# A change to a kernel

A Trainium2 kernel in Tile. Each change is traced through the code before it is run; then its result is given, and at the end why.

## The inputs

From the reference program:

~~~python
kernel_name = 'mk_seq_preln_d2_jaxref_r8_545c63'
~~~

The reference program's inputs, by name, type and shape:

~~~text
L0_attn_h_t: float32 [2, 1024, 128]
L0_attn_W_DQ: float32 [128, 32]
L0_attn_b_DQ: float32 [32]
L0_attn_W_UQ: float32 [32, 1024]
L0_attn_b_UQ: float32 [1024]
L0_attn_W_DKV: float32 [128, 32]
L0_attn_b_DKV: float32 [32]
L0_attn_W_UK: float32 [32, 1024]
L0_attn_b_UK: float32 [1024]
L0_attn_W_UV: float32 [32, 1024]
L0_attn_b_UV: float32 [1024]
L0_attn_W_QR: float32 [32, 256]
L0_attn_b_QR: float32 [256]
L0_attn_W_KR: float32 [128, 32]
L0_attn_b_KR: float32 [32]
L0_attn_W_O: float32 [1024, 128]
L0_attn_b_O: float32 [128]
L0_ffn_gate_w: float32 [8, 128]
L0_ffn_expert_gate: float32 [8, 352, 128]
L0_ffn_expert_up: float32 [8, 352, 128]
L0_ffn_expert_down: float32 [8, 128, 352]
L0_ffn_shared_gate: float32 [352, 128]
L0_ffn_shared_up: float32 [352, 128]
L0_ffn_shared_down: float32 [128, 352]
L1_attn_w_qkv: float32 [128, 384]
L1_attn_w_out: float32 [128, 128]
L1_ffn_Wr: float32 [128, 8]
L1_ffn_br: float32 [8]
L1_ffn_W1: float32 [8, 128, 128]
L1_ffn_b1: float32 [8, 128]
L1_ffn_W2: float32 [8, 128, 128]
L1_ffn_b2: float32 [8, 128]
~~~

## The kernel

This version passes the check below. Parts that the changes do not touch are left out, as marked.

~~~python
import math
from contextlib import ExitStack
from itertools import chain, islice, zip_longest
import ml_dtypes
import numpy as np
import concourse.bass as bass
import concourse.tile as tile
from concourse import mybir
from concourse.masks import make_identity
from concourse._compat import with_exitstack
F32 = mybir.dt.float32
BF16 = mybir.dt.bfloat16
I32 = mybir.dt.int32
AF = mybir.ActivationFunctionType
ALU = mybir.AluOpType
AX = mybir.AxisListType
PSUM = bass.MemoryType.PSUM
P = 128
B, S, D = 2, 1024, 128
NT = S // P
NTT = B * NT
NE = 8
LN_EPS = 1e-5
H0, DC, DR = 8, 32, 32
DA = DC + 1
QSCALE = 1.0 / math.sqrt(128 + DR)
FF = 352
FCH = ((0, 128), (128, 128), (256, 96))
WE = 2 * FF + 3 * D
NBLK = (2 * S + NE * (P - 1)) // P
H1, DH, NG = 16, 8, 4
SCALE1 = DH ** -0.5
MASKED = -(2.0 ** 100)
IN_ORDER = {mybir.EngineType.PE, mybir.EngineType.DVE, mybir.EngineType.Pool}
IN_ORDER.add(mybir.EngineType.SP)
ALL_IN_ORDER = IN_ORDER | {mybir.EngineType.Activation}
XB = 12
KP = 9 * DH
@with_exitstack
def two_layers(ctx: ExitStack, tc: tile.TileContext, a: dict, out: bass.AP):
    nc = tc.nc
    const = ctx.enter_context(tc.tile_pool(name="const", bufs=1))
    xt_pool = ctx.enter_context(tc.tile_pool(name="xt", bufs=2))
    small = ctx.enter_context(tc.tile_pool(name="small", bufs=3))
    ffn = ExitStack()
    w_ffn = ffn.enter_context(tc.tile_pool(name="w_ffn", bufs=1, side="right"))
    rt = ffn.enter_context(tc.tile_pool(name="rt", bufs=1, side="right"))
    x = const.tile([P, NTT, D], F32, name="x")
# ... lines 49 to 53 left out
    ident = const.tile([P, P], F32, name="ident")
    make_identity(nc, ident)
    identb = const.tile([P, P], BF16, name="identb")
    make_identity(nc, identb)
    mask_st = const.tile([P, P], BF16, name="mask_st")
# ... lines 59 to 63 left out
    mask_ts = const.tile([P, P], BF16, name="mask_ts")
# ... lines 65 to 69 left out
    mhalf = const.tile([P, NT], F32, name="mhalf")
    nc.gpsimd.memset(mhalf, -0.5)
    rev_i = const.tile([P, NE], I32, name="rev_i")
    nc.gpsimd.iota(rev_i, pattern=[[-1, NE]], base=NE, channel_multiplier=0)
    rev = const.tile([P, NE], F32, name="rev")
    nc.vector.tensor_copy(rev, rev_i)
    end_i = const.tile([P, 1], I32, name="end_i")
    nc.gpsimd.iota(end_i, pattern=[[0, 1]], base=NE * P, channel_multiplier=1)
    row_end = const.tile([P, 1], F32, name="row_end")
    nc.vector.tensor_copy(row_end, end_i)
    def load(name, shape, src):
        t = const.tile(shape, F32, name=name)
        nc.scalar.dma_start(t, src)
        return t
    w_lat = load("w_lat", [P, 160], a["w_lat"])
    b_q = load("b_q", [DC, 1], a["b_q"])
# ... lines 86 to 88 left out
    def layernorm_steps(b, bank, xt, keep=None, halves=(0, 1), fine=False, pool=False):
        stats = small.tile([P, NT, 6], F32, name="stats")
        mv = small.tile([P, NT, 2], F32, name="mv")
        rows = [4 * half + i for half in halves for i in range(4)]
        for n in rows:
            nc.vector.bn_stats(stats[:, n, :], x[:, b * NT + n, :])
            nc.vector.bn_aggr(mv[:, n, :], stats[:, n, :])
            if fine and n % 2:
                yield
        rstd = small.tile([P, len(rows)], F32, name="rstd")
        inverse = rsqrt_pool if pool else rsqrt_steps
        for _ in inverse(mv[:, rows[0] : rows[-1] + 1, 1], rstd, len(rows)):
            if fine:
                yield
        xns = []
        for m, n in enumerate(rows):
            if keep is None:
                xn = small.tile([P, D], F32, name="xn", bufs=4)
            else:
                xn = keep[:, n, 0:D]
            nc.vector.tensor_scalar(
                xn, x[:, b * NT + n, :], mv[:, n, 0:1], rstd[:, m : m + 1],
                ALU.subtract, ALU.mult,
            )
            xns.append(xn)
            if fine and n % 2:
                yield
        yield
        for h in range(len(halves)):
            tp = bank()
            for i in range(4):
                nc.tensor.transpose(tp[:, i * P : (i + 1) * P], xns[4 * h + i], ident)
            nc.scalar.copy(xt[:, h * 512 : (h + 1) * 512], tp)
            if fine:
                yield
        yield
    def rsqrt_steps(v, rstd, n):
        var = small.tile([P, n], F32, name="var")
        nc.vector.tensor_scalar(var, v, LN_EPS, None, ALU.add)
        half = small.tile([P, n], I32, name="vhalf")
# ... lines 129 to 132 left out
        fix = small.tile([P, n], F32, name="fix")
        for _ in range(4):
# ... lines 135 to 138 left out
    def rsqrt_pool(v, rstd, n):
        var = small.tile([P, n], F32, name="var")
        nc.gpsimd.tensor_scalar(var, v, LN_EPS, None, ALU.add)
        nc.gpsimd.tensor_tensor(rstd, var, mhalf[:, 0:n], ALU.pow)
        fix = small.tile([P, n], F32, name="fix")
        nc.gpsimd.tensor_tensor(fix, rstd, rstd, ALU.mult)
        nc.gpsimd.tensor_tensor(fix, fix, var, ALU.mult)
        nc.gpsimd.tensor_scalar(fix, fix, -0.5, 1.5, ALU.mult, ALU.add)
        nc.gpsimd.tensor_tensor(rstd, rstd, fix, ALU.mult)
        for _ in range(2):
            yield
    def spread(steps, n):
        for _ in steps:
            for _ in range(n):
                yield
    def top2_steps(s, n, low, found):
        for k in range(2):
            top = small.tile([P, n], F32, name=f"top{k}")
            nc.vector.tensor_reduce(top, s, AX.X, ALU.max)
            hot = small.tile([P, n, NE], F32, name=f"hot{k}")
# ... lines 159 to 162 left out
            at = small.tile([P, n], F32, name=f"at{k}")
# ... lines 164 to 168 left out
            if k == 0:
                yield
                rest = small.tile([P, n, NE], F32, name="rest")
                nc.vector.scalar_tensor_tensor(rest, hot, low, s, ALU.mult, ALU.add)
                s = rest
    def top2(s, n, low):
        found = []
        for _ in top2_steps(s, n, low, found):
            pass
        return found
    def after(n, steps, every=1):
        for _ in range(n):
            yield
        yield from spread(steps, every)
    def hurry(steps, n):
        for k, _ in enumerate(steps):
            if k % n == n - 1:
                yield
    def once(f, *args):
        f(*args)
        yield
    def beside(main, extras, ends=False):
        for _ in main:
            extras = [e for e in extras if next(e, e) is not e]
        while ends and extras:
            extras = [e for e in extras if next(e, e) is not e]
        return extras
    wall = w_ffn.tile([P, NE + 1, WE], F32, name="wall")
    xn_d = [tc.dram_tile([S, D], F32, name=f"xn{b}") for b in range(B)]
    ys_d = [tc.dram_tile([NBLK * P, D], F32, name=f"ys{b}") for b in range(B)]
    quot = ExitStack()
    u_pool = quot.enter_context(tc.tile_pool(name="u", bufs=2))
    w_vo = u_pool.tile([P, 2, D], F32, name="w_vo", bufs=1)
    late = []
    tri = rt.tile([P, P], BF16, name="tri")
# ... lines 204 to 208 left out
    onesq = rt.tile([P, P], BF16, name="onesq")
    nc.vector.memset(onesq, 1.0)
    before = rt.tile([P, NE, NE], F32, name="before")
# ... lines 212 to 216 left out
    def counted(name, shape, pattern, by_partition=0):
        t = rt.tile(shape, F32, name=name)
        i = rt.tile([P, P], I32, name="counted")
        n = 1
        for k in shape[1:]:
            n *= k
        nc.gpsimd.iota(i[:, 0:n], pattern=pattern, base=0, channel_multiplier=by_partition)
        nc.vector.tensor_copy(t if len(shape) == 2 else t.rearrange("p a b -> p (a b)"), i[:, 0:n])
        return t
    thr = counted("thr", [P, NE, NT], [[0, NE], [P, NT]])
    nth = counted("nth", [P, NBLK], [[1, NBLK]])
    col = counted("col", [P, P], [[1, P]])
    ids = counted("ids", [P, 2, NT], [[0, 2], [P, NT]], 1)
    PAD = 4
    cums = [rt.tile([P, PAD + NT, NE], BF16, name=f"cum{i}") for i in range(4)]
# ... lines 232 to 234 left out
    def route(b, bank, spare):
        xn = spare().rearrange("p (n d) -> p n d", d=D)
        xt = xt_pool.tile([P, S], F32, name="xt")
        yield from layernorm_steps(b, bank, xt, xn, fine=True, pool=True)
        nc.sync.dma_start(xn_d[b].rearrange("(n p) d -> p n d", p=P), xn)
        yield
        lg = bank()[:, 0 : NT * NE].rearrange("p (n e) -> p n e", e=NE)
        for n in range(NT):
            nc.tensor.matmul(
                lg[:, n, :], xt[:, n * P : (n + 1) * P], gate_w, start=True, stop=True
            )
        yield
        top = small.tile([P, NT], F32, name="lmax")
        nc.vector.tensor_reduce(top, lg, AX.X, ALU.max)
        pr = rt.tile([P, NT, NE], F32, name="probs", bufs=2)
# ... lines 250 to 254 left out
        tot = small.tile([P, NT], F32, name="tot")
# ... lines 256 to 260 left out
        for _ in top2_steps(pr, NT, -2.0, found):
            yield
        (v1, hot1, _), (v2, hot2, _) = found
# ... lines 264 to 282 left out
        t8 = rt.tile([P, NE, NT], F32, name="t8", bufs=2)
# ... lines 284 to 286 left out
        nb = rt.tile([P, NE], F32, name="nblk", bufs=2)
# ... lines 288 to 292 left out
        first = rt.tile([P, NE], F32, name="fblk", bufs=2)
        nc.vector.tensor_reduce(first, t8, AX.X, ALU.add)
        at = rt.tile([P, NT, NE], F32, name="place", bufs=2)
# ... lines 296 to 300 left out
        pf = rt.tile([P, 2, NT], F32, name="posf", bufs=2)
# ... lines 302 to 304 left out
        pos = const.tile([P, 2, NT], I32, name=f"pos{b}")
        nc.vector.tensor_copy(pos, pf)
        yield
        nc.vector.tensor_add(tot, v1, v2)
        nc.vector.tensor_scalar(tot, tot, 1e-20, None, ALU.add)
        nc.vector.reciprocal(tot, tot)
        v = rt.tile([P, 2, NT], F32, name="v", bufs=2)
# ... lines 312 to 315 left out
        for k, (by, op) in enumerate(((P - 1, ALU.bitwise_and), (7, ALU.logical_shift_right))):
            ti = rt.tile([P, 2, NT], I32, name=f"part{k}")
            nc.vector.tensor_scalar(ti, pos, by, None, op)
            tf = rt.tile([P, 2, NT], F32, name=f"partf{k}")
            nc.vector.tensor_copy(tf, ti)
            partf.append(tf)
        bc = [P, 2 * NT, NBLK]
        rb = rt.tile([P, 2 * NT, 2, NBLK], F32, name="rb")
        def flat2(t):
            return t.rearrange("p k n -> p (k n)")
        nc.vector.tensor_tensor(
            rb[:, :, 0, :], nth.unsqueeze(1).to_broadcast(bc),
# ... lines 328 to 337 left out
        of = rt.tile([P, 2, NBLK], F32, name="of", bufs=2)
        def one_hot(k):
            oh = spare().rearrange("p (n d) -> p n d", d=P)
            nc.vector.tensor_tensor(
                oh, col.unsqueeze(1).to_broadcast([P, NT, P]),
                partf[0][:, k, :].unsqueeze(2).to_broadcast([P, NT, P]), ALU.is_equal,
            )
            return oh
        yield
        ohs = [one_hot(0)]
# ... lines 348 to 350 left out
        for k in range(2):
            pi = bank()[:, 0 : 2 * NBLK]
            for n in range(NT):
                nc.tensor.matmul(
# ... lines 355 to 359 left out
            if k == 0:
                nc.vector.tensor_copy(o2, pi)
            else:
                nc.vector.tensor_tensor(o2, o2, pi, ALU.add)
        row = rt.tile([P, NBLK], I32, name=f"row{b}")
# ... lines 365 to 367 left out
        nc.vector.tensor_tensor(first, first, nb, ALU.add)
        bc = [P, NBLK, NE]
        gone = rt.tile(bc, F32, name="gone")
        nc.vector.tensor_tensor(
            gone, nth.unsqueeze(2).to_broadcast(bc), first.unsqueeze(1).to_broadcast(bc), ALU.is_ge
        )
        ef = rt.tile([P, NBLK], F32, name="ef", bufs=2)
        nc.vector.tensor_reduce(ef, gone, AX.X, ALU.add)
        nc.vector.tensor_scalar(ef, ef, float(NE - 1), float(WE), ALU.min, ALU.mult)
        base = rt.tile([P, NBLK], I32, name=f"base{b}")
        nc.vector.tensor_scalar(base, ef, float(WE), None, ALU.add)
        routed[b] = xt, pos, base, row, of[:, 1, :]
        yield
    xb_pool = ffn.enter_context(tc.tile_pool(name="xb", bufs=XB, side="right"))
    xbs, turns = {}, set()
    def get(b):
        row = routed[b][3]
        for j in range(NBLK):
            while j >= XB and (b, (j - XB) // 4) not in turns:
                yield
            xb = xb_pool.tile([P, D], F32, name="xb")
            nc.gpsimd.indirect_dma_start(
                out=xb, out_offset=None, in_=xn_d[b],
                in_offset=bass.IndirectOffsetOnAxis(ap=row[:, j : j + 1], axis=0),
                bounds_check=S - 1, oob_is_err=True,
            )
            xbs[b, j] = xb
            yield
    with ExitStack() as att:
        ps = att.enter_context(tc.tile_pool(name="ps", bufs=3, space=PSUM))
        pn = att.enter_context(tc.tile_pool(name="pn", bufs=1, space=PSUM))
        pu = att.enter_context(tc.tile_pool(name="pu", bufs=1, space=PSUM))
        wa = att.enter_context(tc.tile_pool(name="wa", bufs=1))
        lat = att.enter_context(tc.tile_pool(name="lat", bufs=2))
        q_pool = att.enter_context(tc.tile_pool(name="q", bufs=6))
        e0_pool = att.enter_context(tc.tile_pool(name="e0", bufs=10))
        s_pool = att.enter_context(tc.tile_pool(name="s", bufs=4))
        def bank0():
            return ps.tile([P, 512], F32, tag="ps", name="bank0")
        def spare0():
            t = e0_pool.tile([P, 2, 512], F32, tag="ex0", name="spare")
            return t.rearrange("p a b -> p (a b)")
        quot_bank = [lambda: pn.tile([P, 512], F32, tag="pn", name="y")]
        w_up = q_pool.tile([P, 3, H0, DA], F32, tag="q2", name="w_up")
        nc.scalar.dma_start(w_up, a["w_up"])
        w_o = q_pool.tile([P, H0, D], F32, tag="q2", name="w_o")
        nc.scalar.dma_start(w_o, a["w_o"].rearrange("(h d) e -> d h e", d=P))
        g = wa.tile([DA, H0, DC + DR], F32, name="g")
# ... lines 416 to 427 left out
        gc = wa.tile([DA, H0], F32, name="gc")
        gp = ps.tile([P, H0, DA], F32, tag="ps", name="gp")
# ... lines 430 to 435 left out
        vo = ps.tile([P, 2, D], F32, tag="ps", name="vo")
# ... lines 437 to 444 left out
        bv = q_pool.tile([P, H0, P], F32, tag="q2", name="bv")
        nc.vector.tensor_copy(bv, w_up[:, 2, :, DC : DC + 1].to_broadcast([P, H0, P]))
        bo = ps.tile([P, D], F32, tag="ps", name="bo")
# ... lines 448 to 451 left out
        b_all = wa.tile([P, D], F32, name="b_all")
        nc.vector.tensor_tensor(b_all, bo, b_o, ALU.add)
        onesb = wa.tile([P, P], BF16, name="onesb")
        nc.vector.memset(onesb, 1.0)
        ones32 = wa.tile([P, DC], F32, name="ones32")
        nc.vector.memset(ones32, 1.0)
        mps = [wa.tile([P, 4, 4, 64], BF16, name=f"mp{i}") for i in range(2)]
        for t in mps:
            nc.gpsimd.memset(t, 0.0)
        mrs = [wa.tile([P, 2, S], BF16, name=f"mr{i}") for i in range(2)]
        ctx_b, qs, last_rows = {}, {}, {}
        def prepare(b):
            xt = xt_pool.tile([P, S], F32, name="xt")
            xn = e0_pool.tile([P, NT, D], F32, tag="ex0", name="xn0")
            yield from layernorm_steps(b, bank0, xt, xn)
            cq = lat.tile([DA, S], F32, name="cq")
            nc.gpsimd.memset(cq[DC:DA, :], 1.0)
            key2 = lat.tile([P, S], F32, name="key2")
            pq = ps.tile([P, S], F32, tag="ps", name="pcq")
            pk = ps.tile([P, S], F32, tag="ps", name="pk")
            for i in range(2):
                cols = slice(512 * i, 512 * (i + 1))
                nc.tensor.matmul(
                    pq[:DC, cols], w_lat[:, 0:DC], xt[:, cols], start=True, stop=True
                )
            for i in range(2):
                cols = slice(512 * i, 512 * (i + 1))
                nc.tensor.matmul(
                    pk[:, cols], w_lat[:, DC:160], xt[:, cols], start=True, stop=True
                )
            nc.vector.tensor_scalar(cq[0:DC, :], pq[:DC, :], b_q, None, ALU.add)
            nc.vector.tensor_scalar(key2, pk, b_kr, None, ALU.add)
            yield
            val = lat.tile([P, NT, DC], F32, name="val")
            pv = ps.tile([P, NT, DC], F32, tag="ps", name="pv")
            for n in range(NT):
                nc.tensor.matmul(
                    pv[:, n, :], xt[:, n * P : (n + 1) * P], w_lat[:, DC : 2 * DC],
                    start=True, stop=True,
                )
# ... lines 492 to 494 left out
            cc = lat.tile([P, H0, NT], F32, name="cc")
            pc = ps.tile([P, NT, H0], F32, tag="ps", name="pc")
# ... lines 497 to 507 left out
        def queries(i):
# ... lines 509 to 511 left out
            for pr in range(2):
                pq = ps.tile([P, S], F32, tag="ps", name="pq")
# ... lines 514 to 519 left out
                q2 = q_pool.tile([P, S], F32, tag="q2", name="q2")
# ... lines 521 to 523 left out
        def maxima0(i):
            b, hg = divmod(i, 2)
            _, key2, _, cc = ctx_b[b]
            mx2 = small.tile([P, 4, NT, 2], F32, name="mx2a", bufs=2)
            rows = None
            for st in range(NT):
                for c in range(2):
                    for pr in range(2):
                        sc = ps.tile([P, 2, 512], F32, tag="ps", name="sc")
# ... lines 533 to 542 left out
                        yield
                    if rows and c:
                        rows()
                        rows = None
                if st % 4 == 3:
                    half = st // 4
                    sts = slice(4 * half, 4 * half + 4)
                    m4 = small.tile([P, 4, 4], F32, name="m4", bufs=2)
# ... lines 551 to 557 left out
                    for k in range(3):
                        nc.vector.tensor_copy(mp[:, :, :, k], m4)
                        if k < 2:
                            r = small.tile([P, 4, 4], F32, name=f"mq{k}", bufs=2)
                            nc.vector.tensor_tensor(r, m4, mp[:, :, :, k], ALU.subtract)
                            m4 = r
                    def rows(half=half, mp=mp):
                        pm = ps.tile([P, 2, 512], F32, tag="ps", name="pm")
                        for j in range(4):
                            for n in range(4):
                                nc.tensor.matmul(
                                    pm[
                                        64 * (j % 2) : 64 * (j % 2) + 64, j // 2,
                                        n * P : (n + 1) * P,
                                    ],
                                    mp[:, j, n, :], identb, start=True, stop=True,
                                )
                        nc.scalar.copy(mrs[i % 2][:, :, 512 * half : 512 * half + 512], pm)
            last_rows[i] = rows
        def attend0(i):
            b, hg = divmod(i, 2)
            _, key2, val, _ = ctx_b[b]
            mr = mrs[i % 2]
            def run():
                if late:
                    late.pop(0)()
            adder = nc.vector if i == 2 * B - 1 else nc.gpsimd
            for c in range(2):
                cols = slice(512 * c, 512 * (c + 1))
                ud = None
                sums = []
                for k in range(NT):
                    es = []
                    for pr in range(2):
                        sc = ps.tile([P, 2, 512], F32, tag="ps", name="sc")
# ... lines 593 to 604 left out
                        ex = e0_pool.tile([P, 2, 512], F32, name="ex0")
                        nc.scalar.activation(ex, sc, AF.Exp)
                        es.append(ex)
                        if k == 1:
                            t = s_pool.tile([P, 2, 512], F32, name="sum")
# ... lines 610 to 619 left out
                    if ud is None:
                        ud = pu.tile([P, 512], F32, tag="pu", name="ud")
                    def values(k=k, es=es, ud=ud):
                        for j in range(4):
                            nc.tensor.matmul(
                                ud[DC * j : DC * (j + 1), :], val[:, k, :],
                                es[j // 2][:, j % 2, :], start=(k == 0), stop=(k == NT - 1),
                            )
# ... lines 628 to 631 left out
                def end(c=c, ud=ud, sums=sums, es=es, values=values):
                    values()
                    us = u_pool.tile([P, 2, 512], F32, name="us", bufs=1)
                    nc.scalar.copy(us[:, 0, :], ud)
                    den = pn.tile([P, 512], F32, tag="pn", name="den")
# ... lines 637 to 643 left out
                    ot = u_pool.tile([P, 512], F32, name="ot0", bufs=1)
                    def divide(n):
                        cs = slice(n * P, (n + 1) * P)
                        rden = u_pool.tile([P, P], F32, name="rden")
                        nc.vector.reciprocal(rden, us[:, 1, cs])
                        nc.vector.tensor_tensor(ot[:, cs], us[:, 0, cs], rden, ALU.mult)
                    def add():
                        y = quot_bank[0]().rearrange("p (n d) -> p n d", d=D)
                        for n in range(4):
                            nc.tensor.matmul(
                                y[:, n, :], ot[:, n * P : (n + 1) * P], w_vo[:, hg, :],
                                start=True, stop=True,
                            )
                        n0 = b * NT + 4 * c
                        nc.vector.tensor_add(
                            x[:, n0 : n0 + 4, :], y, x[:, n0 : n0 + 4, :]
                        )
                    for n in range(4):
# ... lines 662 to 667 left out
        for _ in prepare(0):
            pass
        for _ in queries(0):
            pass
        n = 2 * B
        for i in range(n + 1):
# ... lines 674 to 678 left out
            if i == n:
                ahead = chain(hurry(route(0, bank0, spare0), 2), get(0))
            def more():
                if i == 1:
                    yield from prepare(1)
                if i + 1 < n:
                    yield from queries(i + 1)
            passes.append(spread(more(), 4))
            if i < n:
                with tc.manual_schedule(engines={mybir.EngineType.PE}):
                    for _ in zip_longest(*passes):
                        pass
            else:
                with tc.manual_schedule(engines=IN_ORDER):
                    for _ in zip_longest(*passes):
                        next(ahead, None)
    ma = ctx.enter_context(tc.tile_pool(name="ma", bufs=2, space=PSUM, reuse_waits="tile"))
    sa = ctx.enter_context(tc.tile_pool(name="sa", bufs=3, space=PSUM, reuse_waits="tile"))
    pu1 = ctx.enter_context(tc.tile_pool(name="pu1", bufs=1, space=PSUM, reuse_waits="tile"))
    def banks():
        return ma.tile([P, 2, 512], F32, tag="ma", name="banks")
    def bank1():
        return sa.tile([P, 512], F32, tag="sa", name="bank1")
    hid = ffn.enter_context(tc.tile_pool(name="hid", bufs=2, side="right", reuse_waits="tile"))
    sgp = ffn.enter_context(tc.tile_pool(name="sg", bufs=2, side="right", reuse_waits="tile"))
    blk = ffn.enter_context(tc.tile_pool(name="blk", bufs=2, side="right", reuse_waits="tile"))
    hds = [blk.tile([P, 3 * D], F32, name=f"hds{i}", bufs=1) for i in range(3)]
    for t in hds:
        nc.gpsimd.memset(t[:, FF:], 0.0)
    def shared(b):
        xt = routed[b][0]
        for gi in range(2):
            cols = slice(512 * gi, 512 * (gi + 1))
            n0 = b * NT + 4 * gi
            hd = hid.tile([P, 3, 512], F32, name="hd")
            for c, (f0, fn) in enumerate(FCH):
                gu = ma.tile([P, 2, 512], F32, tag="ma", name="gu")
                for s in range(2):
                    nc.tensor.matmul(
                        gu[:fn, s, :], wall[:, 0, FF * s + f0 : FF * s + f0 + fn],
                        xt[:, cols], start=True, stop=True,
                    )
                sl = sgp.tile([P, 512], F32, name="sl")
                nc.scalar.activation(sl[:fn], gu[:fn, 0, :], AF.Silu)
                nc.vector.tensor_mul(hd[:fn, c, :], sl[:fn], gu[:fn, 1, :])
                yield
            yield
            acc = bank1().rearrange("p (n d) -> p n d", d=D)
            for i in range(4):
                for c, (f0, fn) in enumerate(FCH):
                    c0 = 2 * FF + D * c
                    nc.tensor.matmul(
                        acc[:, i, :], hd[:fn, c, i * P : (i + 1) * P],
                        wall[:fn, 0, c0 : c0 + D], start=(c == 0), stop=(c == 2),
                    )
            nc.vector.tensor_add(x[:, n0 : n0 + 4, :], acc, x[:, n0 : n0 + 4, :])
    flat = wall.rearrange("p e w -> p (e w)")
    def blocks(b):
        _, _, base, row, weight = routed[b]
        back = ys_d[b].rearrange("(n p) d -> p n d", p=P)
        groups = [(j, min(4, NBLK - j)) for j in range(0, NBLK, 4)]
        xbts, e0s = {}, {}
        def turn(gi):
            j, m = groups[gi]
            tp = bank1()
            for i in range(m):
                nc.tensor.transpose(tp[:, i * P : (i + 1) * P], xbs[b, j + i], ident)
            xbt = blk.tile([P, 4 * P], F32, name="xbt")
            nc.scalar.copy(xbt[:, : m * P], tp[:, : m * P])
            xbts[gi] = xbt
            turns.add((b, gi))
        def up(j):
# ... lines 751 to 756 left out
            gu = ma.tile([P, 2, 512], F32, tag="ma", name="gub")
            for s in range(2):
                nc.tensor.matmul(
                    gu[:, s, 0:FF], xbts[j // 4][:, (j % 4) * P : (j % 4 + 1) * P],
                    flat[:, bass.ds(e0 + FF * s, FF)], start=True, stop=True,
                )
            sl = sgp.tile([P, FF], F32, name="slb")
# ... lines 764 to 766 left out
        def mid(j):
            ht = bank1()[:, 0 : 3 * P].rearrange("p (c n) -> p c n", n=P)
            for c in range(3):
                nc.tensor.transpose(
                    ht[:, c, :], hds[j % 3][:, c * P : (c + 1) * P], ident
                )
            h = blk.tile([P, 3, P], F32, name="hts")
            nc.scalar.copy(h, ht)
            hts[j] = h
        ybs = {}
        def down(j):
            gi = j // 4
            if gi not in ybs:
                ybs[gi] = blk.tile([P, 4, D], F32, name="yb")
            y = pu1.tile([P, D], F32, tag="pu1", name="yblk")
            for c, (f0, fn) in enumerate(FCH):
                nc.tensor.matmul(
                    y, hts[j][:fn, c, :],
                    flat[:fn, bass.ds(e0s[j] + (2 * FF + D * c), D)],
                    start=(c == 0), stop=(c == 2),
                )
            nc.vector.tensor_scalar(
                ybs[gi][:, j % 4, :], y, weight[:, j : j + 1], None, ALU.mult
            )
            j0, m = groups[gi]
            if j == j0 + m - 1:
                nc.sync.dma_start(back[:, j0 : j0 + m], ybs[gi][:, :m])
        turn(0)
        for j in range(NBLK + 2):
            if j < NBLK:
                if j % 4 == 2 and j // 4 + 1 < len(groups):
                    turn(j // 4 + 1)
                up(j)
            if 0 <= j - 1 < NBLK:
                mid(j - 1)
            if 0 <= j - 2:
                down(j - 2)
            yield
    def combine(b, half):
        pos = routed[b][1]
        for k in range(2):
            for n in range(4 * half, 4 * half + 4):
                nc.gpsimd.indirect_dma_start(
                    out=x[:, b * NT + n, :], out_offset=None, in_=ys_d[b],
                    in_offset=bass.IndirectOffsetOnAxis(ap=pos[:, k, n : n + 1], axis=0),
                    bounds_check=NBLK * P - 1, oob_is_err=True, compute_op=ALU.add,
                )
                yield
    def quotients():
        quot_bank[0] = bank1
        while late:
            late.pop(0)()
            if len(late) % 2 == 0:
                yield
    def spare1():
        return hid.tile([P, 3, 512], F32, tag="hd", name="spare")[:, 0:2].rearrange("p a b -> p (a b)")
    def experts():
        yield from blocks(0)
        passed.append("blocks")
        yield from shared(0)
        passed.append("shared")
        yield from shared(1)
        yield from blocks(1)
    passed = []
    def rows1():
        yield from hurry(route(1, bank1, spare1), 3)
        rows = get(1)
        while "blocks" not in passed:
            next(rows, None)
            yield
        for _ in range(2):
            next(rows, None)
            yield
        for half in range(2):
            for n, _ in enumerate(combine(0, half)):
                if n % 2:
                    next(rows, None)
                yield
            passed.append(half)
        yield from rows
    main = experts()
    extras = [ahead, quotients(), after(3, rows1())]
    with tc.manual_schedule(engines=ALL_IN_ORDER):
        extras = beside(islice(main, 8), extras)
    quot.close()
    early = ctx.enter_context(tc.tile_pool(name="early", bufs=1, reuse_waits="tile"))
    rope = ctx.enter_context(tc.tile_pool(name="rope", bufs=2, reuse_waits="tile"))
    qkp = [
        [early.tile([P, 4, S], BF16, name=f"{n}p{i}") for n in ("q", "k")] for i in range(3)
    ]
    WH, HV = 32, DH + 1
    vps = [early.tile([P, NT, H1 * HV + WH], F32, name=f"vp{b}") for b in range(B)]
    for t in vps:
        nc.gpsimd.memset(t, 1.0)
    ct = early.tile([P, S], F32, name="ct")
    nc.scalar.dma_start(ct, a["cos_t"])
    st_ = early.tile([P, S], F32, name="st")
    nc.scalar.dma_start(st_, a["sin_t"])
    ones1 = early.tile([1, P], F32, name="ones1")
    nc.vector.memset(ones1, 1.0)
    parts_d = [tc.dram_tile([2, 3, P, S], BF16, name=f"parts{b}") for b in range(B)]
    firsts = {}
    def heads(b, half, xt):
        cols = slice(512 * half, 512 * (half + 1))
        yield from layernorm_steps(b, bank1, xt[:, cols], None, (half,), True, b == 1)
        if half == 0:
            first = early.tile([P, P], F32, name=f"first{b}")
            nc.vector.tensor_copy(first, xt[:, 0:1].to_broadcast([P, P]))
            firsts[b] = first
        def turned(i):
            ta = rope.tile([P, 512], F32, name="ta")
            tb = rope.tile([P, 512], F32, name="tb")
            pab = banks()
            for k, w in enumerate((w_qkv, w_rot)):
                nc.tensor.matmul(
                    pab[:, k, :], w[:, D * i : D * (i + 1)], xt[:, cols],
                    start=True, stop=True,
                )
            yield
            nc.vector.tensor_tensor(ta, pab[:, 0, :], ct[:, cols], ALU.mult)
            nc.vector.tensor_tensor(tb, pab[:, 1, :], st_[:, cols], ALU.mult)
            eng, lag = (nc.gpsimd, 2) if b else (nc.vector, 1)
            eng.tensor_tensor(ta, ta, tb, ALU.add)
            for k in range(3):
                for _ in range(lag):
                    yield
                h = rope.tile([P, 512], BF16, name=f"qk{k}")
                nc.scalar.copy(h, ta)
                nc.sync.dma_start(parts_d[b][i, k, :, cols], h)
                if b == 0 and half == 1:
                    due.append(fetch(0, [(k, i)]))
                if k < 2:
                    yield
                    eng.tensor_tensor(ta, ta, h, ALU.subtract)
            yield
        due = []
        for _ in zip_longest(turned(0), chain([0], turned(1))):
            yield
            while len(due) > 2:
                next(due.pop(0))
        for f in due:
            yield
            next(f)
        if half:
            pv = banks().rearrange("p a (n d) -> p (a n) d", d=D)
            for n in range(NT):
                nc.tensor.matmul(
                    pv[:, n, :], xt[:, n * P : (n + 1) * P], w_qkv[:, 2 * D : 3 * D],
                    start=True, stop=True,
                )
            nc.scalar.copy(
                vps[b][:, :, 0 : H1 * HV].rearrange("p n (h d) -> p n h d", d=HV)[:, :, :, 0:DH],
                pv.rearrange("p n (h d) -> p n h d", d=DH),
            )
            yield
    def wait_for(what, steps):
        while what not in passed:
            yield
        yield from steps
    def fetch(i, whats=None):
        b, gr = divmod(i, NG)
        rows = slice(4 * DH * gr, 4 * DH * (gr + 1))
        for k, what in whats or [(k, what) for k in range(3) for what in range(2)]:
            for n in range(3):
                pair = 3 * k + n if what == 0 else 3 * n + k
                nc.sync.dma_start(
                    qkp[i % 3][what][DH * pair : DH * (pair + 1)].rearrange("d j s -> d (j s)"),
                    parts_d[b][what, k, rows, :].rearrange("(d j) s -> d (j s)", j=4),
                )
            yield
    def halves(i):
        return (1, 0) if i < B * NG - 1 else (0, 1)
    def maxima(i):
        qp, kp = qkp[i % 3]
        mx = small.tile([P, 4, NT], F32, name="mx")
        mx2 = small.tile([P, 4, NT // 2, 2], F32, name="mx2")
        ready = []
        def tile_of(st, c, heads):
            s0 = st * P
# ... lines 946 to 950 left out
            for n, j in enumerate(heads):
                diag = c1 == s0 + P
                nc.tensor.matmul(
                    sc[:, n, 0:w], qp[0:KP, j, s0 : s0 + P], kp[0:KP, j, c0:c1],
                    start=True, stop=not diag,
                )
                if diag:
# ... lines 958 to 960 left out
            hs = slice(heads[0], heads[-1] + 1)
            to = mx[:, hs, st] if st < NT // 2 else mx2[:, hs, st - NT // 2, c]
            nc.vector.tensor_reduce(to, sc[:, :, 0:w], AX.X, ALU.max, negate=True)
        def send(half, mp):
            tp = sa.tile([48, P], BF16, tag="sa", name="tp_m")
            nc.tensor.transpose(tp, mp.rearrange("p k j n -> p (k j n)"), identb)
            mt = small.tile([48, P], BF16, name="mt")
# ... lines 968 to 976 left out
        def take():
            if ready and ready[0][0] == 0:
                ready.pop()[1]()
            elif ready:
                ready[0][0] -= 1
        for half in halves(i):
            for st in range(4 * half + 3, 4 * half - 1, -1):
                for c in range(half + 1):
                    w = min(st * P + P - 512 * c, 512)
                    for heads in ((0, 1, 2, 3),) if w <= 256 else ((0, 1), (2, 3)):
                        tile_of(st, c, heads)
                        take()
# ... lines 989 to 991 left out
            if half:
                nc.vector.tensor_tensor(m4, mx2[:, :, :, 0], mx2[:, :, :, 1], ALU.min)
            mp = small.tile([P, 3, 4, 4], BF16, name="mp")
            rest = m4
            for k in range(3):
                if k < 2:
                    nc.gpsimd.tensor_copy(mp[:, k], rest)
                    r = small.tile([P, 4, 4], F32, name=f"mr{k}") if k == 0 else mp[:, 2]
                    nc.gpsimd.tensor_tensor(r, rest, mp[:, k], ALU.subtract)
                    rest = r
            ready.append([1, lambda half=half, mp=mp: send(half, mp)])
            yield
        late.append(ready.pop()[1])
    def both_heads(b, xt):
        halves = [heads(b, half, xt) for half in range(2)]
        ready = [2 * b + half for half in range(2)]
        return [wait_for(n, after(6 if b == 0 else 3, h)) for n, h in zip(ready, halves)]
    def heads0():
        xt = xt_pool.tile([P, S], F32, name="xt")
        for _ in hurry(zip_longest(*both_heads(0, xt)), 2):
            yield
        yield
        passed.append("fetched")
        yield from after(4, fetch(1))
    def results1():
        for half in range(2):
            yield from spread(combine(1, half), 2)
            passed.append(2 + half)
    def heads1():
        xt = xt_pool.tile([P, S], F32, name="xt")
        for _ in zip_longest(*both_heads(1, xt)):
            yield
    late = []
    first_maxima = wait_for("fetched", maxima(0))
    with tc.manual_schedule(engines=ALL_IN_ORDER):
        for _, kp in qkp:
            nc.sync.dma_start(kp[KP : KP + 3].rearrange("k j s -> k (j s)"), a["ones"])
        extras += [heads0(), first_maxima]
        extras = beside(main, extras)
        extras += [results1(), heads1()]
        while first_maxima in extras:
            extras = beside(islice([0], 1), extras)
    ffn.close()
    u1_pool = ctx.enter_context(tc.tile_pool(name="u1", bufs=6, reuse_waits="tile"))
    e_pool = ctx.enter_context(tc.tile_pool(name="e", bufs=17, reuse_waits="tile"))
    o_pool = ctx.enter_context(tc.tile_pool(name="o", bufs=2, reuse_waits="tile"))
    f_pool = ctx.enter_context(tc.tile_pool(name="f", bufs=2, reuse_waits="tile"))
    us = {}
    def attend(i):
        b, gr = divmod(i, NG)
        qp, kp = qkp[i % 3]
        us[i] = u1_pool.tile([P, S], F32, name="u1")
        up = None
        steps = [(c, k) for c in halves(i) for k in range(4 * c + 4)]
        for n, (c, k) in enumerate(steps):
            t0 = k * P
            c0, lo, hi = 512 * c, max(512 * c, t0), 512 * c + 512
            w = hi - lo
            m = 1 if w > 256 else 2
            es = []
            for j0 in range(0, 4, m):
                sc = bank1().rearrange("p (m w) -> p m w", m=m)
                for j in range(m):
                    nc.tensor.matmul(
                        sc[:, j, 0:w], kp[0 : KP + 3, j0 + j, t0 : t0 + P],
                        qp[0 : KP + 3, j0 + j, lo:hi], start=True, stop=True,
                    )
                ex = e_pool.tile([P, 512], F32, name="ex").rearrange("p (m w) -> p m w", m=m)
                nc.scalar.activation(ex[:, :, 0:w], sc[:, :, 0:w], AF.Exp, scale=SCALE1)
                if lo == t0:
                    on = ex[:, :, 0:P]
                    nc.gpsimd.affine_select(
                        out=on, in_=on, compare_op=ALU.is_ge, fill=0.0, base=0,
                        pattern=[[0, m], [1, P]], channel_multiplier=-1,
                    )
                es += [ex[:, j, 0:w] for j in range(m)]
                if m == 1 and j0 == 1:
                    yield
            if n % 2 == 0:
                flush()
            if k == 0:
                up = pu1.tile([P, 512], F32, tag="pu1", name="up")
            def values(c=c, k=k, lo=lo, c0=c0, es=es, up=up, end=(t0 + P == hi)):
                for j in range(4):
                    h = HV * (4 * gr + j)
                    nc.tensor.matmul(
                        up[WH * j : WH * (j + 1), lo - c0 :],
                        vps[b][:, k, h : h + WH], es[j],
                        start=(k == 0), stop=end,
                    )
                if end:
                    nc.scalar.copy(us[i][:, 512 * c : 512 * (c + 1)], up)
            late.append(values)
            yield
    def flush():
        for f in late:
            f()
        late.clear()
    chosen = {}
    def choose(b):
        pv = bank1()
        nc.tensor.matmul(
            pv[:, 0:P], w_qkv[:, 2 * D : 3 * D], firsts[b], start=True, stop=True
        )
        v0 = f_pool.tile([P, P], F32, name="v0")
        nc.vector.tensor_copy(v0, pv[:, 0:P])
        yield
        pr = bank1()
        nc.tensor.matmul(pr[:, 0:D], v0, w_out1, start=True, stop=False)
        nc.tensor.matmul(pr[:, 0:D], ones1, x[0:1, b * NT, :], start=False, stop=True)
        r0 = f_pool.tile([P, D], F32, name="r0")
        nc.vector.tensor_copy(r0, pr[:, 0:D])
        stats = f_pool.tile([P, 6], F32, name="rstats")
        mv = f_pool.tile([P, 2], F32, name="rmv")
        nc.vector.bn_stats(stats, r0)
        nc.vector.bn_aggr(mv, stats)
        rstd = f_pool.tile([P, 1], F32, name="rrstd")
        yield from rsqrt_pool(mv[:, 1:2], rstd, 1)
        nc.vector.tensor_scalar(r0, r0, mv[:, 0:1], rstd, ALU.subtract, ALU.mult)
        yield
        yield
        pt = bank1()
        nc.tensor.transpose(pt[:, 0:P], r0, ident)
        rt0 = f_pool.tile([P, P], F32, name="rt0")
        nc.vector.tensor_copy(rt0, pt[:, 0:P])
        yield
        rt = bank1()
        nc.tensor.matmul(rt[:, :NE], rt0, w_r, start=True, stop=True)
        rs = small.tile([P, 1, NE], F32, name="rs")
        nc.vector.tensor_tensor(rs[:, 0, :], rt[:, :NE], b_r, ALU.add)
        w1, w2, b1, b2 = [], [], [], []
        for k, (_, _, at) in enumerate(top2(rs, 1, -3.0e38)):
            row = f_pool.tile([P, 1], I32, name=f"row{k}")
            nc.vector.tensor_scalar(row, at, float(-P), row_end, ALU.mult, ALU.add)
            ex = f_pool.tile([P, 1], I32, name=f"exp{k}")
            nc.vector.tensor_scalar(ex, at, -1.0, float(NE), ALU.mult, ALU.add)
            for kept, name, src, idx, width, last in (
                (w1, "w1", "w1", row, D, NE * D - 1), (b1, "b1", "b1", row, 1, NE * D - 1),
                (w2, "w2", "w2", row, D, NE * D - 1), (b2, "b2", "b2", ex, D, NE - 1),
            ):
                t = f_pool.tile([P, width], F32, name=f"{name}_{k}")
                nc.gpsimd.indirect_dma_start(
                    out=t, out_offset=None, in_=a[src],
                    in_offset=bass.IndirectOffsetOnAxis(ap=idx, axis=0),
                    bounds_check=last, oob_is_err=True,
                )
                kept.append(t)
                yield
        yield
        bsum = f_pool.tile([P, D], F32, name="bsum")
        nc.gpsimd.tensor_tensor(bsum, b2[0], b2[1], ALU.add)
        nc.gpsimd.tensor_scalar(bsum, bsum, 0.5, None, ALU.mult)
        chosen[b] = (w1, w2, b1, bsum)
        yield
    def finish(b, half):
        ot = o_pool.tile([P, 512], F32, name="ot")
        for i in range(4):
            s0 = (4 * half + i) * P
            tp = bank1().rearrange("p (h d) -> p h d", d=WH)
            for gr in range(NG):
                nc.tensor.transpose(
                    tp[:, 4 * gr : 4 * gr + 4, :], us[NG * b + gr][:, s0 : s0 + P], ident
                )
            yield
            rden = small.tile([P, H1], F32, name="rden")
            nc.vector.reciprocal(rden, tp[:, :, DH])
            o = o_pool.tile([P, H1 * DH], F32, name="o")
# ... lines 1159 to 1167 left out
        py = bank1().rearrange("p (n d) -> p n d", d=D)
        for i in range(4):
            nc.tensor.matmul(
                py[:, i, :], ot[:, i * P : (i + 1) * P], w_out1, start=True, stop=True
            )
        n0 = b * NT + 4 * half
        nc.vector.tensor_add(x[:, n0 : n0 + 4, :], py, x[:, n0 : n0 + 4, :])
        yield
        xt = o_pool.tile([P, 512], F32, name="xth")
        yield from layernorm_steps(b, bank1, xt, None, (half,), True, True)
        w1, w2, b1, bsum = chosen[b]
        nc.vector.tensor_tensor(
            x[:, n0 : n0 + 4, :], x[:, n0 : n0 + 4, :],
            bsum.unsqueeze(1).to_broadcast([P, 4, D]), ALU.add,
        )
        hs = []
        for k in range(2):
            ph = bank1()
            nc.tensor.matmul(ph, w1[k], xt, start=True, stop=True)
            hk = f_pool.tile([P, 512], F32, name=f"h{k}", bufs=1)
            nc.scalar.activation(hk, ph, AF.Gelu, bias=b1[k])
            hs.append(hk)
            yield
        py = bank1().rearrange("p (n d) -> p n d", d=D)
# ... lines 1192 to 1196 left out
                )
        res = f_pool.tile([P, 4, D], F32, name="res")
        nc.vector.scalar_tensor_tensor(
            res, py, 0.5, x[:, n0 : n0 + 4, :], ALU.mult, ALU.add
        )
        nc.sync.dma_start(
            out[n0 * P : (n0 + 4) * P, :].rearrange("(n p) d -> p n d", p=P), res
        )
        yield
    n = B * NG
    for i in range(1, n + 1):
        passes = []
        if i < n:
            passes.append(maxima(i))
        passes.append(attend(i - 1))
        if i + 1 < n:
            extras.append(after(1, fetch(i + 1)))
        b, gr = divmod(i, NG)
        if gr == 1:
            extras.append(after(4, choose(b), 3))
        if gr == 0:
            first, other = halves(i - 1)
            extras.append(after(18 if first else 9, finish(b - 1, first)))
            extras.append(after(30, finish(b - 1, other)))
        with tc.manual_schedule(engines=ALL_IN_ORDER if i < 4 else IN_ORDER):
            extras = beside(zip_longest(*passes), extras)
            if i == n:
                flush()
                extras = beside((), extras, True)
def kernel(**inputs):
    import numpy as np
    import concourse.bacc as bacc
    from concourse.bass_utils import run_bass_kernel_spmd
    i = {k: np.asarray(v) for k, v in inputs.items()}
    def l0(k):
        return i["L0_attn_" + k]
    def with_bias(w):
        return np.concatenate([l0("W_" + w), l0("b_" + w)[None]], axis=0)
    def ffn(w):
        return np.concatenate([i["L0_ffn_shared_" + w][None], i["L0_ffn_expert_" + w]], axis=0)
    def by_column(w):
        return w.reshape(-1, w.shape[1] // (4 * DH), 4, DH).swapaxes(2, 3).reshape(w.shape)
    half = np.arange(0, 8, 2, dtype=np.float32) / np.float32(8)
    freqs = np.arange(S, dtype=np.float32)[:, None] * (
        np.float32(1.0) / np.power(np.float32(10000.0), half)
    )[None, :].astype(np.float32)
    arrays = {
        "h": l0("h_t").reshape(B * S, D),
        "w_lat": np.concatenate([l0("W_DQ")] + 2 * [l0("W_DKV"), l0("W_KR")], axis=1),
        "b_q": l0("b_DQ")[:, None],
        "b_kr": np.concatenate(2 * [l0("b_DKV"), l0("b_KR")])[:, None],
        "b_v": l0("b_DKV"),
        "w_up": np.stack(
            [with_bias(w).reshape(DA, H0, P).transpose(2, 1, 0) for w in ("UQ", "UK", "UV")],
            axis=1,
        ),
        "w_qr": with_bias("QR").reshape(DA, H0, DR),
# ... lines 1254 to 1259 left out
        "w_qkv": np.concatenate(
            [by_column(i["L1_attn_w_qkv"][:, : 2 * D]), i["L1_attn_w_qkv"][:, 2 * D :]], axis=1
        ),
        "w_out": i["L1_attn_w_out"],
# ... lines 1264 to 1268 left out
        "cos_t": by_column(np.tile(np.cos(freqs), (1, 2 * H1))).T,
        "sin_t": by_column(
            np.tile(np.concatenate([-np.sin(freqs), np.sin(freqs)], axis=1), (1, H1))
# ... lines 1272 to 1282 left out
    args = {
        k[3:-5]: nc.dram_tensor(k, v.shape, mybir.dt.from_np(v.dtype), kind="ExternalInput").ap()
        for k, v in arrays.items()
    }
    out = nc.dram_tensor("out_0_dram", (B * S, D), F32, kind="ExternalOutput").ap()
    with tile.TileContext(nc) as tc:
        two_layers(tc, args, out)
    r = run_bass_kernel_spmd(nc, [arrays], core_ids=[0])
    return r.results[0]["out_0_dram"].reshape(B, S, D)
~~~

## The check

Each version is built for the chip and then run in the instruction-level simulator with its race detector on. The run must end, and the outputs must be finite and agree with the reference within bounds. A version can fail by a data race, a semaphore race, a deadlock, NaN or inf, wrong values, a read of memory that it has not written, or a refusal by the build. The simulator fills memory that was never written with NaN and refuses most reads of bytes that still belong to an earlier tile. Tile gives a tile its slot at its first write; tiles of one tag take their slots in the order in which the code first writes them, while other ready work may be reordered; a deadlock over slots is found when the kernel is built. The race detector takes semaphore waits and drains, with what follows from them, as order. Queue order serves between TensorE's matmuls and transposes, except in the row-tile case below; on another engine it does not order a compute instruction's write after an earlier compute instruction's read, whatever the distance. It also counts as data races, when nothing orders them, two engines on one PSUM bank and 32-partition quadrant, reads included; two matmuls from different row tiles of one tiling mode into one bank and quadrant; and two Pool instructions in which different Q7 cores both read or both write the same 16 partitions, the cores being counted from each operand's start partition. A wait on an engine's compute instruction covers its earlier compute instructions. Most reads of SBUF or PSUM bytes last written under another tensor's name are refused, padding included.

## Change 1, to the kernel above

~~~diff
--- before.py
+++ after.py
@@ -802,14 +802,19 @@
             if 0 <= j - 2:
                 down(j - 2)
             yield
+    got = {}
     def combine(b, half):
         pos = routed[b][1]
+        got[b, half] = got_pool.tile([P, 4, D], F32, name="got")
         for k in range(2):
-            for n in range(4 * half, 4 * half + 4):
+            for n in range(4):
                 nc.gpsimd.indirect_dma_start(
-                    out=x[:, b * NT + n, :], out_offset=None, in_=ys_d[b],
-                    in_offset=bass.IndirectOffsetOnAxis(ap=pos[:, k, n : n + 1], axis=0),
-                    bounds_check=NBLK * P - 1, oob_is_err=True, compute_op=ALU.add,
+                    out=got[b, half][:, n, :], out_offset=None, in_=ys_d[b],
+                    in_offset=bass.IndirectOffsetOnAxis(
+                        ap=pos[:, k, 4 * half + n : 4 * half + n + 1], axis=0
+                    ),
+                    bounds_check=NBLK * P - 1, oob_is_err=True,
+                    compute_op=ALU.add if k else ALU.bypass,
                 )
                 yield
     def quotients():
@@ -828,20 +833,20 @@
         yield from shared(1)
         yield from blocks(1)
     passed = []
+    def wait_for(what, steps):
+        while what not in passed:
+            yield
+        yield from steps
     def rows1():
         yield from hurry(route(1, bank1, spare1), 3)
         rows = get(1)
-        while "blocks" not in passed:
-            next(rows, None)
-            yield
-        for _ in range(2):
-            next(rows, None)
-            yield
+        for _ in islice(rows, XB):
+            yield
+        yield from wait_for("blocks", after(2, ()))
         for half in range(2):
             for n, _ in enumerate(combine(0, half)):
                 if n % 2:
-                    next(rows, None)
-                yield
+                    yield
             passed.append(half)
         yield from rows
     main = experts()
@@ -850,6 +855,7 @@
         extras = beside(islice(main, 8), extras)
     quot.close()
     early = ctx.enter_context(tc.tile_pool(name="early", bufs=1, reuse_waits="tile"))
+    got_pool = ctx.enter_context(tc.tile_pool(name="got", bufs=2, reuse_waits="tile"))
     rope = ctx.enter_context(tc.tile_pool(name="rope", bufs=2, reuse_waits="tile"))
     qkp = [
         [early.tile([P, 4, S], BF16, name=f"{n}p{i}") for n in ("q", "k")] for i in range(3)
@@ -868,6 +874,11 @@
     firsts = {}
     def heads(b, half, xt):
         cols = slice(512 * half, 512 * (half + 1))
+        n0 = b * NT + 4 * half
+        nc.vector.tensor_tensor(
+            x[:, n0 : n0 + 4, :], x[:, n0 : n0 + 4, :], got[b, half], ALU.add
+        )
+        yield
         yield from layernorm_steps(b, bank1, xt[:, cols], None, (half,), True, b == 1)
         if half == 0:
             first = early.tile([P, P], F32, name=f"first{b}")
@@ -885,7 +896,7 @@
             yield
             nc.vector.tensor_tensor(ta, pab[:, 0, :], ct[:, cols], ALU.mult)
             nc.vector.tensor_tensor(tb, pab[:, 1, :], st_[:, cols], ALU.mult)
-            eng, lag = (nc.gpsimd, 2) if b else (nc.vector, 1)
+            eng, lag = (nc.gpsimd, 2) if b else (nc.vector, 2)
             eng.tensor_tensor(ta, ta, tb, ALU.add)
             for k in range(3):
                 for _ in range(lag):
@@ -919,10 +930,6 @@
                 pv.rearrange("p n (h d) -> p n h d", d=DH),
             )
             yield
-    def wait_for(what, steps):
-        while what not in passed:
-            yield
-        yield from steps
     def fetch(i, whats=None):
         b, gr = divmod(i, NG)
         rows = slice(4 * DH * gr, 4 * DH * (gr + 1))
@@ -1005,24 +1012,25 @@
     def both_heads(b, xt):
         halves = [heads(b, half, xt) for half in range(2)]
         ready = [2 * b + half for half in range(2)]
-        return [wait_for(n, after(6 if b == 0 else 3, h)) for n, h in zip(ready, halves)]
+        return [wait_for(n, after(6 if b == 0 else 4, h)) for n, h in zip(ready, halves)]
     def heads0():
         xt = xt_pool.tile([P, S], F32, name="xt")
-        for _ in hurry(zip_longest(*both_heads(0, xt)), 2):
+        for _ in hurry(zip_longest(*both_heads(0, xt)), 3):
             yield
         yield
         passed.append("fetched")
-        yield from after(4, fetch(1))
+        yield from fetch(1)
     def results1():
         for half in range(2):
-            yield from spread(combine(1, half), 2)
+            yield from spread(combine(1, half), 1 + half)
             passed.append(2 + half)
     def heads1():
         xt = xt_pool.tile([P, S], F32, name="xt")
         for _ in zip_longest(*both_heads(1, xt)):
             yield
+        passed.append("heads1")
     late = []
-    first_maxima = wait_for("fetched", maxima(0))
+    first_maxima = wait_for("fetched", after(4, hurry(maxima(0), 2)))
     with tc.manual_schedule(engines=ALL_IN_ORDER):
         for _, kp in qkp:
             nc.sync.dma_start(kp[KP : KP + 3].rearrange("k j s -> k (j s)"), a["ones"])
@@ -1210,7 +1218,7 @@
             passes.append(maxima(i))
         passes.append(attend(i - 1))
         if i + 1 < n:
-            extras.append(after(1, fetch(i + 1)))
+            extras.append(after(1, wait_for("heads1" if i + 1 == NG else "fetched", fetch(i + 1))))
         b, gr = divmod(i, NG)
         if gr == 1:
             extras.append(after(4, choose(b), 3))
~~~

### Trace

1. Hunks in order.
 - `combine`: gathers into a new tile `got[b, half]`, `[P, 4, D]` F32, from `got_pool`. For k=0 `compute_op` is `ALU.bypass`, for k=1 `ALU.add`. The `pos` column becomes `4 * half + n`.
 - `wait_for` moves up. `rows1` takes `islice(rows, XB)`, waits for "blocks", and issues two gathers per step.
 - `got_pool`: bufs=2, 2 KiB per slot, opened between `early` and `rope`.
 - `heads`: a DVE add of `got` into `x`, then a yield.
 - `turned`: lag 2 instead of 1 for b=0.
 - `both_heads`: 4 instead of 3 for b=1. `heads0`: hurry 3, with `fetch(1)` at once. `results1`: spread 1 then 2. "heads1" is passed.
 - `first_maxima`: a delay of 4 and hurry 2.
 - Main loop: `fetch(i + 1)` waits for "heads1" or "fetched".

2. Names. `got_pool` is bound after the first `beside(islice(main, 8), ...)`. Is `combine` reached earlier? NBLK = (2048 + 1016)//128 = 23, so `blocks(0)` yields 25 times and "blocks" is passed on main step 26. The pool exists by then. `wait_for` now stands before `rows1` and its old copy is gone.

3. `get(1)` in `rows1`. Formerly `next(rows, None)` ran until "blocks". For j=12, `(b, (j - XB) // 4) not in turns` asks for (1, 0), which only `blocks(1)` adds, so the pulls past twelve did nothing. `islice(rows, XB)` draws exactly j=0..11 and leaves j=12 untouched. The slot waits for the twelve are on batch 0's `xb` readers as before.

4. Are `xbs[1, 12..15]` traced before `turn(3)` reads them? Main: `blocks(0)` steps 1-25, `shared(0)` 26-33, `shared(1)` 34-41, `blocks(1)` with j=0 at step 42. `turn(3)` comes at j=10, step 52. `rows1` at its earliest yields at 26 and 27, gathers half 0 at 28-31, passes 0 at 32, gathers half 1 at 32-35, passes 1 at 36, then waits in `get`. From step 42 the rows j=12.. follow one per step: 12-15 at 42-45. `turn(2)` comes at 48, so j=20..22 follow from 50. A slip of a few steps in `rows1` is absorbed.

5. First write of `got`. k=0 with bypass writes each `got[b, half][:, n, :]` for n=0..3, 128 partitions by 128 columns, so all bytes are written. k=1 then accumulates over the same slice. Could an add overtake the plain gather? The Trainium skill's DMA page says an accumulate needs the earlier DMA's semaphore. Both touch one tile, so Tile records the dependency and emits that wait. The gathers are issued on Pool, which accumulation requires. Destinations are named once and sources may repeat. `pos[:, k, 4 * half + n : ...+ 1]` covers columns 0-3 and 4-7, the former indices.

6. Slots of `got`. Four tiles share two slots: got[1,0] takes got[0,0]'s. Its reader is the add in `heads(0, 0)`, traced near step 34. `results1` joins only after main ends near step 67. The old readers are on an in-order DVE queue ahead, so no cycle arises.

7. Does the earlier start of `heads(0, ·)` read `x` before `shared(0)` has added? "0" is passed at 32 at the earliest; heads0 runs three inner steps per outer step, so the six delays then take 32 and 33, and the add comes at 34 or later. `shared(0)` writes n0=0 at step 30 and n0=4 at step 34, main being advanced before the extras. `heads(0, 1)` starts at 38 at the earliest. Each half finds its shared term already traced.
 The new add `x, x, got` is a `tensor_tensor` with SBUF operands all at partition 0, same shape, legal on DVE. LN follows on the updated rows, and the residual in `x` keeps the routed sum, so `choose` and `finish` still see it.

8. `xt` for heads0 takes a slot from the pool of two. Route(0)'s `xt` is last read by `shared(0)`'s matmuls at step 32. The first ACT copy into the new tile needs some ten inner steps after 34, near step 37. The release therefore precedes it in trace order.

9. Fetch of batch 0. `due.append(fetch(0, [(k, i)]))` reads all columns of `parts_d[0]`, including half 0's. Half 0 starts four outer steps, twelve inner steps, before half 1, over the same body length, so its stores are traced first. Lag 2 keeps that. `fetch(1)` runs after `heads0` has exhausted both halves, so it reads finished DRAM.

10. Could hurried `maxima(0)` finish before main? "fetched" falls near 48, plus 4, then some ten steps: about 63, against 67. The yields inside `maxima` are partly left out. In that case the `while first_maxima in extras` loop is empty, and `results1` and `heads1` run entirely after `ffn.close()`. Do they touch closed pools? They use `pos` (const), `ys_d` (DRAM), `got`, `xt`, `small`, `rope`, `early`, and the `sa`/`ma` PSUM pools, all in `ctx`. Nothing from `ffn`.

11. Does `fetch(4)` then finish before `maxima(4)` at i=4? Count from T=1 at i=1. `results1` passes 2 at T=9 and 3 at T=9+16=25. `heads(1, 1)` starts at 29: one yield, nine in LN (2+2+2+1+1+1), eleven in `turned`, one for `pv`; "heads1" is passed at T=51. `fetch(4)`, added at i=3, issues its six groups at T=51-56. `attend` has halves (1, 0): c=1 gives 6·2+2=14 yields, c=0 gives 2·2+2=6, so 20 per pass and at least 60 over i=1..3. 56 is within 60. It fits by four steps, so qkp[1] is written first; attend(1) was its last reader, at i=2.

12. PSUM `ma`, bufs=2. `pab` lives across one yield. The halves' `turned` phases are 12 or 16 inner steps apart, and `turned(0)` reads its tile before `turned(1)` takes one, so one such tile is alive at a time. One main tile may come between, which uses the other slot. The two tiles per step of hurried `maxima(0)` come when `heads0` is finished and `heads1` has not begun its matmuls. The `tile_of` allocation is left out and not guessed.

13. Space: 4 KiB more on the left side while `ffn` holds the right. Visible tiles include 48 KiB of qkp, 11 KiB of vps, 14 KiB of rope and 38.25 KiB of wall; several `const` tiles sit in left-out lines, so the total cannot be formed. A tight fit is possible, but no printed line shows an overflow.

14. Weighing. The riskiest new access is the accumulate gather into `got` after the plain gather; same-tile tracking closes it, and the `heads` add reads a fully written tile. The schedule margins (steps 7, 11) are thin but hold. What remains is the unseen space total and the unseen yields. The forecast is a pass.

Verdict before the run: it passes the check (chance of passing: 77 in 100).

### Result

The version passed the check. It also gave the right result on a Trainium2 chip.

## Why change 1 passed

A near version produced NaN or inf:

~~~text
NonfiniteError: parts1_3287 has 16384 nan elements, 50%
~~~

From that version to this one:

~~~diff
--- before.py
+++ after.py
@@ -1023,5 +1023,5 @@
     def results1():
         for half in range(2):
-            yield from spread(combine(1, half), 2)
+            yield from spread(combine(1, half), 1 + half)
             passed.append(2 + half)
     def heads1():
@@ -1029,4 +1029,5 @@
         for _ in zip_longest(*both_heads(1, xt)):
             yield
+        passed.append("heads1")
     late = []
     first_maxima = wait_for("fetched", after(4, hurry(maxima(0), 2)))
@@ -1218,5 +1219,5 @@
         passes.append(attend(i - 1))
         if i + 1 < n:
-            extras.append(after(1, fetch(i + 1)))
+            extras.append(after(1, wait_for("heads1" if i + 1 == NG else "fetched", fetch(i + 1))))
         b, gr = divmod(i, NG)
         if gr == 1:
~~~

The weakest place is the fetch of batch 1's first group. In `maxima(4)`'s pass, `qkp[1]` must hold rows copied from `parts_d[1]` after both `heads(1, ·)` have stored all 1024 columns. The code sets no order except trace order: a DRAM read traced before its write has no write to depend on.

In the near version `fetch(4)` ran at a fixed step. Counting i=1 as T=1, with `results1` not advanced earlier and 20 steps to a pass (the yields of `maxima` are partly left out), two yields per gather pass 2 at T=17 and 3 at T=33. Half 0's stores end by T=41; half 1 starts at T=37, and its first store comes after T=47. `fetch(4)` starts at T=42. Each read takes 32 rows by 1024 columns, 32768 elements, and half 1's 512 columns are 16384, which is the message's "16384 nan elements, 50%". The count fits exactly.

This version gates it with `wait_for("heads1" if i + 1 == NG else "fetched", ...)`, set by `passed.append("heads1")` at T=51. `spread(combine(1, half), 1 + half)` makes that early enough: the six groups take T=51-56, before `maxima(4)` at T=61. With two yields throughout they would end about T=64, too late at 20 steps to a pass (not run).

The rule is read from the code; the NaN fill of unwritten memory is the check's.

The trace in hindsight. The forecast was right. Step 11 decided it: "heads1" at T=51, six groups to T=56, 60 steps available; recounted, these hold. It took the gate as given and did not work out that an ungated `fetch(4)` would begin at T=42, before half 1 of `parts_d[1]` is fully stored. Step 13 formed no space total, and the pass settles that it fits. Step 10 guessed `maxima(0)`'s yields, and step 12 left `tile_of` open, both on left-out lines; the pass shows no fault there. The chip run also gave the right result.

To carry over. When a change hurries one generator or delays another, recount the step at which each fetch reads a DRAM tile against the step of the last store to it, and against the first reader of what it fills.
